# A change to a kernel

A Trainium2 kernel in raw Bass. Each change is traced through the code before it is run; then its result is given, and at the end why.

## The inputs

From the reference program:

~~~python
kernel_name = 'mk_xattn_ffn_d1_seqx_r4_8ee709'
~~~

The reference program's inputs, by name, type and shape:

~~~text
x: float32 [1, 2048, 256]
ctx_1024: float32 [1, 1601, 256]
mask_BxS2_ik0: int32 [1, 1601]
L0_xattn_Wq: float32 [256, 256]
L0_xattn_Wk: float32 [256, 256]
L0_xattn_Wv: float32 [256, 256]
L0_xattn_Wo: float32 [256, 256]
L0_xattn_Wg: float32 [256, 256]
L0_xattn_bg: float32 [256]
L0_ffn_gate_w: float32 [256, 8]
L0_ffn_w1: float32 [8, 256, 128]
L0_ffn_w2: float32 [8, 128, 256]
L0_ffn_w3: float32 [8, 256, 128]
~~~

## The kernel

This version passes the check below. Parts that the changes do not touch are left out, as marked.

~~~python
from contextlib import ExitStack
import numpy as np
import concourse.bass as bass
from concourse import mybir
F32 = mybir.dt.float32
BF16 = mybir.dt.bfloat16
F32R = mybir.dt.float32r
I32 = mybir.dt.int32
ALU = mybir.AluOpType
ACT = mybir.ActivationFunctionType
AX_X = mybir.AxisListType.X
P = 128
TOK, KEYS, D, H, DK = 2048, 1601, 256, 16, 16
E, HID = 8, 128
CH = 512
NC = TOK // CH
TPC = CH // P
NT = TOK // P
KT = (KEYS + P - 1) // P
KD = D // P
KP = 1602
G = H // 4
O_BANK = 7
ORDER = (1, 2, 3, 0)
POS = {c: p for p, c in enumerate(ORDER)}
NSLOT = 2
MASKED = -(2.0 ** 99)
FLOOR = -1.0e20
TINY = 1.0e-30
PASS = 1 / 2.4
READ_ACT, READ_DVE, SIGNAL, DRAIN = 50, 65, 30, 170
RELOAD, SWITCH, HOP, LOAD, PIECE = 107, 110, 2500, 9000, 3000
SPREAD = 0.6
AHEAD = 1000
TOLERANCE = 100
MOST = {"st": 3, "mx": 5}
PATIENCE = {"turn": 1000, "route": 3000, "project": 6000, "weights": 0, "feed": 4000}
EPS = 1e-5
VW = DK + 1
Y_BANKS = (5, 6)
Q_PARTS = (0, 0, 1)
K_PARTS = (0, 1, 0)
HALF = P // 2
HP = H // 2
GP = 2
ROW_MASK = len(Q_PARTS) * DK
ROW_MAX = ROW_MASK + 1
ROWS = ROW_MAX + 2
KEYS_OF = ((0, 1), (2,), (3,), ())
FIRST_M = (1, 0, 0, 0)
FIRST_TILE = (0, 8, 12, KT, KT)
ARRIVE = {"x": 5500, "wk": 6800, "wq": 8000, "wv": 12000, "wg": 18000, "ctx": (6800, 8500, 20000, 22000)}
def key_tiles(c):
    return min(TPC * (c + 1), KT)
def key_rows(j):
    return min(P, KEYS - P * j)
def chunk_keys(c):
    return min(CH, KEYS - CH * c)
def unit_width(n, j):
    return CH - max(0, P * (j - TPC * ORDER[n // G]))
def max_pieces(n):
    c, out = ORDER[n // G], []
    for qt in range(TPC):
        i = TPC * c + qt
        seen = min(P * (i + 1), KEYS)
        spans = [(0, min(seen, CH))]
        if seen > CH:
            pieces = -(-(seen - CH) // CH)
            width = -(-(seen - CH) // (2 * pieces)) * 2
            spans += [(min(CH + width * k, seen - width), width) for k in range(pieces)]
        for slot, (k0, w) in enumerate(spans):
            for h in range(4):
                out.append((qt, h, k0, w, i < KT and k0 + w == seen, slot))
    return out
def early(e):
    return POS[e[3]] == 0 if e[1] == "q" else e[3] in KEYS_OF[0]
def fast(e):
    return early(e) and e[2] == 0
def on_dve(e):
    return e[0] == "norm" and e[1] == 0 and POS[e[2]] == 0
# ... lines 81 to 87 left out
        select = {(w, k): [("sel", w, k, pair) for pair in range(4)] for w, k in (("k", 0), ("k", 1), ("q", c))}
# ... lines 89 to 95 left out
def router(c):
    return [("gT", c, 0), ("gT", c, 1), ("wo", c, 0), ("wo", c, 1), ("bn", 1, c), ("stat", 1, c),
            ("norm", 1, c), ("xT1", c, 0), ("xT1", c, 1), ("logits", c), ("rexp", c), ("rank0", c), ("rank1", c),
            ("rank", c), ("sT", c)]
# ... lines 100 to 115 left out
def finish(c):
    return [(kind, c, part) for part in range(2) for kind in ("yT", "out")]
def consumer(e):
    kind = e[0]
    if kind == "kq":
        return "dve" if early(e) else "act"
    if kind == "sel":
        return ("act", "dve")[e[3] % 2]
    if kind in ("v", "xT0", "st", "mT", "sT"):
        return "act"
    if kind in ("gT", "xT1"):
        return "act" if POS[e[1]] < NC - 1 else "dve"
    return "dve" if kind in ("gate", "mx", "oT", "wo", "logits", "a", "b", "yT") else None
def pe_time(e):
    kind = e[0]
    if kind == "kq":
        return 8 * PASS * (chunk_keys(e[3]) if e[1] == "k" else CH)
    if kind == "st":
        return PASS * unit_width(e[2], e[3]) + 25
    if kind == "mx":
        return PASS * max_pieces(e[1])[e[2]][3] + 25
    if kind == "pv":
        return 4 * PASS * unit_width(e[2], e[3]) + 60
    return {"sel": 460, "v": 860, "gate": 1720, "wo": 1720, "xT0": 450, "xT1": 450, "gT": 450, "oT": 450, "sT": 450, "mT": 230,
            "logits": 900, "a": 1380, "b": 1380, "y": 1400, "yT": 500}.get(kind, 0)
def read_time(e):
    kind, per = e[0], (1 / 1.2, READ_ACT) if consumer(e) == "act" else (1 / 0.96, READ_DVE)
    if kind == "kq":
        return (2 if consumer(e) == "act" else 1) * (per[0] * (chunk_keys(e[3]) if e[1] == "k" else CH) + per[1])
    if kind == "st":
        return per[0] * unit_width(e[2], e[3]) + per[1]
    if kind == "mx":
        return per[0] * max_pieces(e[1])[e[2]][3] + per[1]
    if kind in ("v", "logits"):
        return per[0] * D + per[1]
    return per[0] * CH + per[1] + (450 if kind == "oT" else 90 if kind in ("a", "b", "wo", "gate", "yT") else 0)
ALONE = {"bn": ("dve", 750), "stat": ("dve", 1350), "mred": ("dve", 170),
# ... lines 153 to 155 left out
THEN = {"stat": 1050, "mred": 1100, "mT": 2300, "xs": 2300, "ws": 2700, "h": 1200, "hl": 1200, "gm": 750, "norm": 2100}
def make_plan():
# ... lines 158 to 182 left out
    due, before = {}, 0.0
# ... lines 184 to 188 left out
    plan, places, done, others = [], {}, {}, {"pool": [(9500.0, -1, ("v_ones",))], "sp": []}
    lane, last, column, seen = [0.0, 0.0], 0.0, False, 0.0
# ... lines 191 to 193 left out
    def all_st(n):
        return [("st", last_unit[n], n, key_tiles(ORDER[n // G]) - 1, h) for h in range(4)]
    def needs(e):
        kind = e[0]
        if kind in ("bn", "stat", "norm"):
# ... lines 199 to 247 left out
        if kind in ("logits", "rexp", "rank0", "rank1", "rank", "sT"):
# ... lines 249 to 263 left out
        if kind in ("a", "b"):
# ... lines 265 to 279 left out
    def arrival(e):
        kind = e[0]
        if kind == "bn" and not e[1]:
            return ARRIVE["x"] if POS[e[2]] == 0 else 20000
        if kind == "kq":
            return ARRIVE["ctx"][e[3]] if e[1] == "k" else ARRIVE["wq"]
        return {"v": ARRIVE["wv"], "gate": ARRIVE["wg"]}.get(kind, 0)
    def start(e):
# ... lines 288 to 291 left out
        at = max([done[d] for d in needs(e)], default=0.0)
        at = max(at, arrival(e))
        if e in due and seen < due[e] and e not in done:
            return None
        if not pe_time(e):
            return at
        if e[0] == "kq":
            at = max(at, stage_free[kq_count % 2] - pe_time(e))
        if e[0] in ("st", "mx"):
            at = max(at, lane[half(e)], last + 4)
        else:
            at = max(at, *lane)
        if consumer(e):
            at = max(at, min(bank_free[b] for b in banks(e)) + SIGNAL)
        if e[0] in MOST:
            most = MOST[e[0]] if "maxima" in streams else 6
            held = sorted((bank_free[b] for b in range(7) if bank_user[b] and bank_user[b][0] == e[0]), reverse=True)
            if len(held) >= most:
                at = max(at, held[most - 1] + SIGNAL)
        if column != (e[0] == "pv"):
            at += SWITCH
        return at
    def banks(e):
        return range(5) if feeding else range(7)
    def serve(engine, at, cost):
        free[engine] = max(free[engine], at) + cost
        return free[engine]
    def on_pool(e, at):
        begin = max(free["pool"], at)
        others["pool"].append((begin, len(plan), e))
        return serve("pool", at, THEN[e[0]])
    def on_sp(e, at):
        others["sp"].append((at, len(plan), e))
    def alone(e, at):
        nonlocal loaded
        kind = e[0]
        if kind in ALONE:
# ... lines 329 to 331 left out
        if kind in THEN:
            at = on_pool(e, at) + 60
        elif kind in ("kload", "qload"):
            on_sp(e, at)
            loaded = max(loaded, at) + LOAD
            at = loaded + HOP
        elif kind == "sload":
            on_sp(e, at)
            at += PIECE
        elif kind in ("prologue_end", "out"):
# ... lines 342 to 344 left out
    def put(e, at):
        nonlocal last, column, norm, seen, kq_count
        plan.append(e)
        kind = e[0]
        if kind == "bn":
            norm = e[1:]
        elif kind in ("xT0", "xT1") and e[2] == 1:
            norm = None
        if kind == "mx":
            seen += pe_time(e) / total
        if not pe_time(e):
            done[e] = alone(e, at)
            return
        idle = at > max(last, *lane) + 1
        end = at + pe_time(e) + (RELOAD if idle else 0)
        if kind in ("st", "mx"):
            end += 100 if kind == "st" and e[3] >= TPC * ORDER[e[2] // G] else 166 if kind == "mx" and max_pieces(e[1])[e[2]][4] else 0
            lane[half(e)] = end
        else:
            lane[0] = lane[1] = end
        last, column = at, kind == "pv"
        done[e] = end + DRAIN
        engine = consumer(e)
        if engine:
            b = min(banks(e), key=lambda i: (bank_free[i], i))
            places[e] = (b, bank_user[b])
            at = done[e] + SIGNAL
            if kind == "kq":
                ring = kq_count % 2
                kq_index[e[1:]] = ring
                kq_count += 1
                at = serve("act", max(at, stage_free[ring]), 480) + 60
                if early(e):
                    at = serve("dve", at, 600)
                    over = at
                else:
                    at = serve("act", at, 480)
                    begin = max(free["pool"], at)
                    others["pool"].append((begin, len(plan), e))
                    over = serve("pool", at, 1300)
                if not fast(e):
                    on_sp(e, over)
                    over += HOP + 1500
# ... lines 388 to 394 left out
            if kind == "sel":
                stage_free[kq_index[(e[1], 0, e[2])]] = end
            elif kind == "mT":
                done[e] = on_pool(e, at) + 1900
# ... lines 399 to 403 left out
    def deadline(name, e, at):
        if name == "maxima" and e[1] >= G * (NC - 1):
            return first_at[e] + 5000
        if name in ("scores", "maxima") and consumer(e) and e[0] != "mT":
            return free[consumer(e)] - pe_time(e) - DRAIN - (AHEAD if name == "scores" else 0)
        if name == "values" and e[0] == "pv":
            more = sum(len(g) for g in streams["scores"] if g[0][1] <= e[1] + 1) if "scores" in streams else 0
            return free["act"] + more * 476 - pe_time(e) - 400
        if name == "project" and loads_made < 4:
            return first_at[e] + 500
        return first_at[e] + PATIENCE.get(name, 0)
    loads_made = 0
    feeding, first_at = False, {}
    while any(streams.values()):
        best = None
        for name, stream in streams.items():
            heads = stream[0]
            if name in ("scores", "maxima") and len(heads) > 1:
                heads = [next((e for e in heads if half(e) == k), None) for k in range(2)]
                heads = [e for e in heads if e]
            for e in heads[:2]:
                at = start(e)
                if at is None:
                    continue
                at = max(at, last)
                first_at.setdefault(e, at)
                key = (max(0, round((at - last) / TOLERANCE)), deadline(name, e, at))
                if best is None or key < best[0]:
                    best = (key, name, e, at)
        _, name, e, at = best
        streams[name][0].remove(e)
        if not streams[name][0]:
            del streams[name][0]
        if not streams[name]:
            del streams[name]
        if e == ("xs", ORDER[0]):
            feeding = True
        loads_made += e[0] in ("kload", "qload")
        put(e, at)
    return plan, units, places, {k: [e for _, _, e in sorted(v)] for k, v in others.items()}
def half(e):
    return (e[4] if e[0] == "st" else max_pieces(e[1])[e[2]][1]) % 2 if e[0] in ("st", "mx") else 0
def build(nc, x, ctx_t, mask, wq_t, wk_t, wv_t, wo_t, wg_t, bg, gate_w, w1, w2, w3, out):
    plan, units, places, others = make_plan()
    item_at = {}
    for engine in ("act", "dve"):
        item_at.update({e: i for i, e in enumerate([e for e in plan if consumer(e) == engine])})
    kq_at = {e: i for i, e in enumerate([e for e in plan if e[0] == "kq"])}
    kq_list = list(kq_at)
    norm_at = {e[1:]: i for i, e in enumerate([e for e in plan if e[0] == "norm"])}
    last_unit = {n: u for u, (n, _) in enumerate(units)}
    last_st = {e[1]: e for e in plan if e[0] == "st"}
    first_mx = {e[1]: e for e in reversed(plan) if e[0] == "mx"}
    first_of = {e[2]: e for e in reversed(plan) if e[0] == "st"}
    first_st = next(e for e in plan if e[0] == "st")
    last_sel = [e for e in plan if e[0] == "sel"][-1]
    first_sel = next(e for e in plan if e[0] == "sel")
    last_mx = {e[1]: e for e in plan if e[0] == "mx"}
    early = [e for e in plan if e[0] in ("kq", "v", "xT0", "gate", "sel")]
    early_of = {engine: [e for e in early if consumer(e) == engine][-1] for engine in ("act", "dve")}
    sel_of = {engine: [e for e in plan if e[0] == "sel" and consumer(e) == engine][-1] for engine in ("act", "dve")}
    feed_at = {e[1:]: i for i, e in enumerate([e for e in plan if e[0] == "y"])}
    keys_done = G * (NC - 1) - 1
    with ExitStack() as ctx:
        def sb(name, shape, dt, stack=ctx):
            return stack.enter_context(nc.sbuf_tensor(name, shape, dt))
        def sem(name):
            return ctx.enter_context(nc.semaphore(name))
        def scratch(name, shape, dt):
            return nc.dram_tensor(name, shape, dt, kind="Internal").ap()
        k_parts = scratch("k_parts", (2, D, KEYS), F32)
        q_parts = scratch("q_parts", (2, D, TOK), F32)
        s_dram = scratch("s_dram", (E, TOK), F32)
# ... lines 477 to 484 left out
        with ExitStack() as attention:
            kaug1 = sb("kaug1", [P, HP, KP - CH], F32R, attention)
        w_hi = sb("w_hi", [P, E, 3, D], F32R)
        x_hi = sb("x_hi", [P, 2, KD, CH], F32R)
        u_even = sb("u_even", [P, CH], F32)
        sb("spare", [P, HP * (KP - CH) - E * 3 * D - 2 * KD * CH - CH], F32)
        o_sb = sb("o_sb", [P, CH], F32)
        att_sb = sb("att_sb", [P, TPC, D], F32)
        att_t = sb("att_t", [P, KD, CH], F32)
        xn_sb = sb("xn_sb", [P, TPC, D], F32)
        wo_sb = sb("wo_sb", [P, KD, D], F32)
        gw_sb = sb("gw_sb", [P, KD, E], F32)
        ident = sb("ident", [P, P], F32)
        eye_b = sb("eye_b", [P, 3, P], BF16)
        tri_b = sb("tri_b", [P, 3, P], BF16)
        lower = sb("lower", [P, E, E], F32)
        pmax = sb("pmax", [P, 2, TPC, 4, 4], F32)
        rmax = sb("rmax", [P, 2, TPC * 4], F32)
        nmax = sb("nmax", [P, 2, TPC * 4], F32)
        nmax_b = sb("nmax_b", [P, 2, TPC, 2, 2, GP], BF16)
        m_row = sb("m_row", [8, CH], F32R)
        stat6 = sb("stat6", [P, TPC, 6], F32)
        stat2 = sb("stat2", [P, TPC, 2], F32)
        var_e = sb("var_e", [P, TPC], F32)
        rstd = sb("rstd", [P, TPC], F32)
        minus_half = sb("minus_half", [P, TPC], F32)
        rsum = sb("rsum", [P, TPC, 4], F32)
        rinv = sb("rinv", [P, TPC, 4], F32)
        r_max = sb("r_max", [P, TPC], F32)
        r_log = sb("r_log", [P, TPC, E], F32)
        r_exp = sb("r_exp", [P, TPC, E], F32)
        r_sum = sb("r_sum", [P, TPC], F32)
        r_inv = sb("r_inv", [P, TPC], F32)
        r_prob = sb("r_prob", [P, TPC, E], F32)
        r_gt, r_eq = (att_t[:, a, 0:TPC * E * E].rearrange("p (t i j) -> p t i j", t=TPC, i=E) for a in (0, 1))
        r_rank = sb("r_rank", [P, TPC, E], F32)
        scale_sb = sb("scale_sb", [P, TPC, E], F32)
        sT_sb = sb("sT_sb", [E, CH], F32)
        with ExitStack() as early:
            ctx_sb = sb("ctx_sb", [P, KD, KEYS], F32, early)
            wq_sb = sb("wq_sb", [P, KD, D], F32, early)
            wk_sb = sb("wk_sb", [P, KD, D], F32, early)
            wv_sb = sb("wv_sb", [P, KD, D], F32, early)
            wg_sb = sb("wg_sb", [P, KD, D], F32, early)
            xn_t = sb("xn_t", [P, KD, CH], F32, early)
            bg_sb = sb("bg_sb", [P, D], F32, early)
            stage = [sb(f"stage{s}", [P, 2, CH], F32R, early) for s in range(2)]
            rest = sb("rest", [P, CH], F32, early)
            spot = sb("spot", [P, 32], F32, early)
        with ExitStack() as raw:
            w_sb = sb("w_sb", [P, E, 3, D], F32, raw)
        w_lo = sb("w_lo", [P, E, 3, D], F32R)
        u_sb = (u_even, sb("u_odd", [P, CH], F32))
# ... lines 538 to 550 left out
        vflat = vaug[:, 0:KT * H * VW].rearrange("p (t h w) -> p t h w", t=KT, h=H)
        ident_b = eye_b[:, 1, :]
        psum = {i: ctx.enter_context(nc.psum_tensor(f"bank{i}", [P, CH], F32)) for i in range(8)}
        def bank_of(e):
            return psum[places[e][0]]
        def keys_at(b, rows, hp, k0, w):
            side = kaug0[b:b + rows, hp, k0:k0 + w] if k0 < CH else kaug1[b:b + rows, hp, k0 - CH:k0 - CH + w]
            return side
        def made(e):
            return (act_full if consumer(e) == "act" else dve_full), item_at[e] + 1
        def taken(e):
            return (act_read if consumer(e) == "act" else dve_read), item_at[e] + 1
        ld = {k: sem(f"ld_{k}") for k in ("wk", "wq", "wv", "wg", "bg", "wo", "gw", "mask", "w1", "w3", "w2")}
        ld_ctx = [sem(f"ld_ctx{i}") for i in range(NC)]
        ld_x = [sem(f"ld_x{i}") for i in range(NC)]
        consts = sem("consts")
        aug_src = sem("aug_src")
        spot_ready = sem("spot_ready")
# ... lines 569 to 572 left out
        pmax_set = sem("pmax_set")
# ... lines 574 to 576 left out
        dve_full = sem("dve_full")
        dve_read = sem("dve_read")
        hi_ready = sem("hi_ready")
        lo_ready = sem("lo_ready")
# ... lines 581 to 591 left out
        m_landed = [sem(f"m_landed{i}") for i in range(4)]
# ... lines 593 to 612 left out
        def xn_user(i):
            second, c = next(k for k, at in norm_at.items() if at == i)
            return ("xT1" if second else "xT0", c, 1)
        def sel_dst(e):
            _, what, c, pair = e
            if what == "q":
                return qaug[:, 0, pair, :]
            return kaug0[:, pair, :] if c == 0 else kaug1[:, pair, CH * (c - 1):CH * c]
        def lower_part(engine, e):
            i, (_, what, m, c) = kq_at[e], e
            w = min(CH, KEYS - CH * c) if what == "k" else CH
            parts = stage[i % 2]
            engine.wait_ge(hi_ready, i + 1)
            if consumer(e) == "act":
                engine.wait_ge(*taken(e))
            left = rest[:, 0:w] if consumer(e) == "act" else bank_of(e)[:, 0:w]
            return engine.tensor_tensor(parts[:, 1, 0:w], left, parts[:, 0, 0:w], ALU.subtract)
        def lower_made(e):
            if consumer(e) == "dve":
                return taken(e)
            return lo_ready, sum(1 for other, i in kq_at.items() if consumer(other) == "act" and i <= kq_at[e])
        def parts_left(e):
            i = kq_at[e]
            return parts_out[i % 2], 16 * sum(1 for o, k in kq_at.items() if not fast(o) and k % 2 == i % 2 and k <= i)
        @block.sync
        def _(sp):
            def tiles(w):
                return w.rearrange("(a p) n -> p a n", p=P)
            def keys_in(c):
                k0, k1 = CH * c, min(CH * (c + 1), KEYS)
                sp.dma_start(ctx_sb[:, :, k0:k1], tiles(ctx_t)[:, :, k0:k1]).then_inc(ld_ctx[c], 16)
            def weights_in(name, dst, src):
                sp.dma_start(dst[:, :, :], tiles(src)).then_inc(ld[name], 16)
            def rows_in(c):
                xv = x.rearrange("(t p) d -> p t d", p=P)
                sp.dma_start(x_sb[:, TPC * c:TPC * (c + 1), :], xv[:, TPC * c:TPC * (c + 1), :]).then_inc(ld_x[c], 16)
# ... lines 649 to 655 left out
            for half in range(2):
                b = HALF * half + ROW_MASK
                for dst, k0, w in ((kaug0[b:b + 3, 4:HP, :], 0, CH), (kaug1[b:b + 3, 4:HP, :], CH, KP - CH),
                                   (kaug1[b:b + 3, 0:4, CH:KP - CH], 2 * CH, KP - 2 * CH)):
                    sp.dma_start(dst.bitcast(F32), aug_rows[:, k0:k0 + w].bitcast(F32).unsqueeze(1).to_broadcast([3, 4, w])).then_inc(aug_k, 16)
                sp.dma_start(qaug[b:b + 1, 0, 4:HP, :].bitcast(F32),
                             ones_row.bitcast(F32).unsqueeze(1).to_broadcast([1, 4, CH])).then_inc(aug_q, 16)
# ... lines 663 to 670 left out
            for e in others["sp"]:
# ... lines 672 to 680 left out
                elif kind in ("kload", "qload"):
# ... lines 682 to 686 left out
                    if what == "q" and p == 1:
# ... lines 688 to 690 left out
                        for half in range(2):
                            b = HALF * half + ROW_MASK
                            sp.dma_start(qaug[b:b + 1, 1, :, :].bitcast(F32),
                                         kaug0[ROW_MAX:ROW_MAX + 1, 4:5, :].bitcast(F32).to_broadcast([1, HP, CH])).then_inc(aug_q, 16)
                    if what == "q" and p >= 2:
                        sp.wait_ge(*made(last_st[last_unit[G * (p - 1) - 1]]))
# ... lines 697 to 711 left out
                elif kind == "prologue_end":
                    for engine in ("act", "dve"):
                        sp.wait_ge(*taken(early_of[engine]))
                    for s in range(2):
                        sp.wait_ge(*parts_left([o for o in kq_list if not fast(o) and kq_at[o] % 2 == s][-1]))
                    for part, name, src in ((0, "w1", w1), (1, "w3", w3)):
                        dst = w_sb[:, :, part, :].rearrange("p e (a h) -> p e a h", a=KD)
# ... lines 719 to 722 left out
                elif kind == "sT":
                    c = e[1]
                    sp.wait_ge(*taken(e))
                    sp.dma_start(s_dram[:, CH * c:CH * (c + 1)], sT_sb[:, :]).then_inc(s_stored[c], 16)
                elif kind == "sload":
                    _, c, ex = e
# ... lines 729 to 743 left out
        def _(pool):
            def select(dst, src, pattern, base, mult, op, fill):
                return pool.affine_select(out=dst, in_=src, compare_op=op, fill=fill, base=base,
                                          pattern=pattern, channel_multiplier=mult)
            pool.memset(aug_rows.bitcast(F32), 1.0).then_inc(aug_src, 1)
            pool.memset(ones_all.bitcast(F32), 1.0).then_inc(aug_src, 1)
            pool.memset(ident[:, :], 0.0).then_inc(consts, 1)
            pool.memset(minus_half[:, :], -0.5).then_inc(consts, 1)
            pool.memset(sel[:, :, :].bitcast(F32), 0.0).then_inc(sel_ready, 1)
            pool.memset(mark[:, :, :].bitcast(F32), 0.0).then_inc(sel_ready, 1)
            pool.wait_ge(consts, 2)
            select(ident[:, :], ident[:, :], [[-1, P]], 0, 1, ALU.not_equal, 1.0).then_inc(consts, 1)
            marks = mark[:, :, :].bitcast(F32).rearrange("p a (b r) -> p a b r", b=2)
            pool.wait_ge(sel_ready, 2)
            pool.memset(marks[:, 0, :, ROW_MASK:ROW_MAX], 1.0).then_inc(sel_ready, 1)
            pool.memset(marks[:, 1, :, ROW_MAX:ROWS], 1.0).then_inc(sel_ready, 1)
            pool.wait_ge(spot_ready, 1)
            places_of = sel[:, :, :].rearrange("p s (b r d) -> p s b r d", b=2, r=HALF // DK)
            own = spot[:, :].rearrange("p (b d) -> p b d", b=2)
            for s, parts in ((0, K_PARTS), (2, Q_PARTS)):
                for part in range(2):
                    for r in (r for r in range(len(parts)) if parts[r] == part):
                        pool.tensor_copy(places_of[:, s + part, :, r, :], own).then_inc(sel_ready, 1)
            pool.memset(eye_b[:, :, :], 0.0).then_inc(consts, 1)
            pool.memset(tri_b[:, :, :], 0.0).then_inc(consts, 1)
            pool.memset(lower[:, :, :], 1.0).then_inc(consts, 1)
            pool.wait_ge(consts, 6)
            for i in range(3):
                select(eye_b[:, i, :], eye_b[:, i, :], [[-1, P]], HALF * (i - 1), 1, ALU.not_equal, 1.0).then_inc(consts, 1)
                select(tri_b[:, i, :], tri_b[:, i, :], [[-1, P]], HALF * (i - 1), 1, ALU.is_ge, MASKED).then_inc(consts, 1)
            select(lower[:, :, :], lower[:, :, :], [[1, E], [-1, E]], 0, 0, ALU.is_gt, 0.0).then_inc(consts, 1)
            norms = 0
            for e in others["pool"]:
                kind = e[0]
                if kind == "v_ones":
                    pool.memset(vaug[:, :], 1.0).then_inc(v_ones, 1)
                elif kind == "stat":
                    norms += 1
                    pool.wait_ge(var_ready, norms)
                    if norms > 1:
                        pool.wait_ge(xn_ready, norms - 1)
                    pool.tensor_tensor(rstd[:, :], var_e[:, :], minus_half[:, :], ALU.pow).then_inc(rstd_ready, 1)
# ... lines 786 to 822 left out
                elif kind == "mred":
# ... lines 824 to 827 left out
                    if n >= 2:
                        pool.wait_ge(*taken(("mT", n - 2)))
                    pool.tensor_scalar(nmax[:, s, :], rmax[:, s, :], FLOOR, -1.0, ALU.max, ALU.mult).then_inc(nm_step, 1)
                    pool.wait_ge(nm_step, 2 * n + 1)
                    pool.tensor_copy(nmax_b[:, s, :, :, 0, :], view).then_inc(nm_step, 1)
                    pool.wait_ge(nm_step, 2 * n + 2)
                    pool.tensor_tensor(nmax_b[:, s, :, :, 1, :], view, nmax_b[:, s, :, :, 0, :], ALU.subtract).then_inc(nm_ready, 1)
                elif kind == "mT":
                    n = e[1]
                    p, g = n // G, n % G
                    pool.wait_ge(*taken(e))
                    for half in range(2):
                        for part in range(2):
                            row, at = HALF * half + ROW_MAX + part, 4 * half + GP * part
                            pool.dma_start(qaug[row:row + 1, p % 2, GP * g:GP * (g + 1), :].bitcast(F32),
                                         m_row[at:at + GP, :].bitcast(F32)).then_inc(m_landed[n % 4], 16)
                elif kind == "gm":
                    n = e[1]
                    p, g = n // G, n % G
                    c = ORDER[p]
                    view = att_sb[:, :, 64 * g:64 * (g + 1)]
                    pool.wait_ge(*taken(("oT", n)))
                    pool.wait_ge(gate_ready, p + 1)
                    pool.tensor_tensor(view, view,
                                       gate_sb[:, c, :].rearrange("p (t d) -> p t d", t=TPC)[:, :, 64 * g:64 * (g + 1)],
                                       ALU.mult).then_inc(gated, 1)
        @block.scalar
        def _(act):
            xv = x.rearrange("(t p) d -> p t d", p=P)
            c = ORDER[0]
            act.dma_start(x_sb[:, TPC * c:TPC * (c + 1), :], xv[:, TPC * c:TPC * (c + 1), :]).then_inc(ld_x[c], 16)
# ... lines 859 to 861 left out
            act.dma_start(bg_sb[:, :], bg.partition_broadcast(P)).then_inc(ld["bg"], 16)
            for e in plan:
                kind = e[0]
                if kind == "kq":
# ... lines 866 to 933 left out
                elif kind == "mT":
                    n = e[1]
                    act.wait_ge(*made(e))
                    if n:
                        act.wait_ge(m_landed[(n - 1) % 4], 64 * ((n - 1) // 4 + 1))
                    act.activation(m_row[:, :], bank_of(e)[0:8, 0:CH // 2].bitcast(BF16), ACT.Copy).then_inc(act_read, 1)
                elif kind == "sT":
                    c = e[1]
                    act.wait_ge(*made(e))
                    if POS[c]:
                        act.wait_ge(s_stored[ORDER[POS[c] - 1]], 16)
                    act.activation(sT_sb[:, :], bank_of(e)[0:E, :], ACT.Copy).then_inc(act_read, 1)
                elif kind == "rexp":
                    c = e[1]
# ... lines 948 to 980 left out
        def _(dve):
            steps = [0]
            def step(ins):
                ins.then_inc(dve_step, 1)
                steps[0] += 1
                dve.wait_ge(dve_step, steps[0])
            dve.memset(pmax[:, :, :, :, :], MASKED).then_inc(pmax_set, 1)
            dve.wait_ge(pmax_set, 1)
            dve.wait_ge(ld["mask"], 64)
            dve.wait_ge(aug_src, 2)
            for pair in range(4):
                row, w = 32 * pair, 2 * CH if pair else KEYS
                dve.tensor_scalar(idle_rows[row:row + 1, 0:w], mask_i[row:row + 1, 0:w], 0, MASKED,
                                  ALU.is_equal, ALU.mult).then_inc(bias_ready, 1)
            dve.wait_ge(consts, 3)
            dve.tensor_reduce(spot[:, :], ident[:, :].rearrange("p (a j) -> p j a", a=4), AX_X, ALU.add).then_inc(spot_ready, 1)
            norms = 0
            for e in plan:
# ... lines 999 to 1002 left out
                if kind == "kq" and consumer(e) == "dve":
                    lower_part(dve, e).then_inc(dve_read, 1)
                elif kind == "sel" and consumer(e) == "dve":
                    dve.tensor_copy(sel_dst(e), bank[:, :]).then_inc(dve_read, 1)
                elif kind == "bn":
                    _, second, c = e
                    if not second:
                        dve.wait_ge(ld_x[c], 16)
                    else:
# ... lines 1012 to 1015 left out
                elif kind == "stat":
# ... lines 1017 to 1024 left out
                    step(last)
                    dve.tensor_scalar(var_e[:, :], stat2[:, :, 1], EPS, None, ALU.add).then_inc(var_ready, 1)
                elif kind == "norm" and on_dve(e):
                    c = e[2]
# ... lines 1029 to 1033 left out
                elif kind == "xT1" and consumer(e) == "dve":
                    _, c, half = e
                    dve.wait_ge(gated, G * (POS[c] + 1))
                    dst = gate_sb[:, c, :].rearrange("p (a t q) -> p t a q", a=KD, q=P)[:, 2 * half:2 * half + 2, :, :]
                    dve.tensor_copy(dst, bank[:, :].rearrange("p (t a q) -> p t a q", t=2, a=KD)).then_inc(dve_read, 1)
                elif kind == "gT" and consumer(e) == "dve":
                    _, c, half = e
                    dve.wait_ge(*made(("wo", ORDER[POS[c] - 1], 1)))
                    dst = att_t[:, :, :].rearrange("p a (t q) -> p t a q", q=P)[:, 2 * half:2 * half + 2, :, :]
                    dve.tensor_copy(dst, bank[:, :].rearrange("p (t a q) -> p t a q", t=2, a=KD)).then_inc(dve_read, 1)
                elif kind == "gate":
                    _, c, half = e
                    if (POS[c], half) == (0, 0):
                        dve.wait_ge(ld["bg"], 16)
                    dve.tensor_tensor(gate_sb[:, c, CH * half:CH * (half + 1)].rearrange("p (t d) -> p t d", t=2),
                                      bank[:, :].rearrange("p (t d) -> p t d", t=2),
                                      bg_sb[:, :].unsqueeze(1).to_broadcast([P, 2, D]), ALU.add).then_inc(dve_read, 1)
                elif kind == "mx":
                    _, n, k = e
                    qt, h, k0, w, _, slot = max_pieces(n)[k]
                    dve.tensor_reduce(pmax[:, n % 2, qt, h, slot:slot + 1], bank[:, 0:w], AX_X,
                                      ALU.max).then_inc(dve_read, 1)
                elif kind == "mred":
                    n = e[1]
                    dve.wait_ge(*taken(last_mx[n]))
                    if n >= 2:
                        dve.wait_ge(nm_ready, n - 1)
                    dve.tensor_reduce(rmax[:, n % 2, :], pmax[:, n % 2, :, :, :].rearrange("p t h k -> p (t h) k"), AX_X,
                                      ALU.max).then_inc(mx_reduced, 1)
                elif kind == "oT":
                    n = e[1]
                    p, g = n // G, n % G
                    view = bank[:, :].rearrange("p (t h w) -> p t h w", t=TPC, h=4)
                    step(dve.tensor_scalar(rsum[:, :, :], view[:, :, :, DK], TINY, None, ALU.max))
                    step(dve.reciprocal(rinv[:, :, :], rsum[:, :, :]))
                    if g == 0 and p:
                        dve.wait_ge(*made(("gT", ORDER[p - 1], 1)))
                    dve.tensor_tensor(att_sb[:, :, 64 * g:64 * (g + 1)].rearrange("p t (h d) -> p t h d", h=4),
                                      view[:, :, :, 0:DK], rinv[:, :, :].unsqueeze(3).to_broadcast([P, TPC, 4, DK]),
                                      ALU.mult).then_inc(dve_read, 1)
                elif kind == "wo":
                    _, c, half = e
                    t0 = TPC * c + 2 * half
                    view = x_sb[:, t0:t0 + 2, :]
                    dve.tensor_tensor(view, bank[:, :].rearrange("p (t d) -> p t d", t=2), view,
                                      ALU.add).then_inc(dve_read, 1)
                elif kind == "logits":
                    c = e[1]
                    view = bank[:, 0:TPC * E].rearrange("p (t e) -> p t e", t=TPC)
                    step(dve.tensor_reduce(r_max[:, :], view, AX_X, ALU.max))
                    dve.tensor_tensor(r_log[:, :, :], view, r_max[:, :].unsqueeze(2).to_broadcast([P, TPC, E]),
                                      ALU.subtract).then_inc(r_log_ready, 1)
                    dve.wait_ge(r_log_ready, POS[c] + 1)
                    dve.memset(r_sum[:, :], 0.0).then_inc(dve_read, 1)
                elif kind == "rank0":
                    c = e[1]
                    dve.wait_ge(r_exp_ready, POS[c] + 1)
                    dve.wait_ge(*taken(("logits", c)))
                    step(dve.tensor_reduce(r_sum[:, :], r_exp[:, :, :], AX_X, ALU.add))
                    step(dve.reciprocal(r_inv[:, :], r_sum[:, :]))
                    step(dve.tensor_tensor(r_prob[:, :, :], r_exp[:, :, :],
                                           r_inv[:, :].unsqueeze(2).to_broadcast([P, TPC, E]), ALU.mult))
                elif kind == "rank1":
                    c = e[1]
                    dve.wait_ge(*made(("wo", c, 1)))
                    four = [P, TPC, E, E]
                    other = r_prob[:, :, :].unsqueeze(2).to_broadcast(four)
                    own = r_prob[:, :, :].unsqueeze(3).to_broadcast(four)
                    dve.tensor_tensor(r_gt[:, :, :, :], other, own, ALU.is_gt).then_inc(dve_step, 1)
                    dve.tensor_tensor(r_eq[:, :, :, :], other, own, ALU.is_equal).then_inc(dve_step, 1)
                    steps[0] += 2
                    dve.wait_ge(dve_step, steps[0])
                elif kind == "rank":
                    c = e[1]
                    four = [P, TPC, E, E]
                    dve.wait_ge(consts, 13)
                    step(dve.tensor_tensor(r_eq[:, :, :, :], r_eq[:, :, :, :],
                                           lower[:, :, :].unsqueeze(1).to_broadcast(four), ALU.mult))
                    step(dve.tensor_tensor(r_gt[:, :, :, :], r_gt[:, :, :, :], r_eq[:, :, :, :], ALU.add))
                    step(dve.tensor_reduce(r_rank[:, :, :], r_gt[:, :, :, :], AX_X, ALU.add))
                    if POS[c]:
                        dve.wait_ge(*made(("sT", ORDER[POS[c] - 1])))
                    dve.scalar_tensor_tensor(out=scale_sb[:, :, :], in0=r_rank[:, :, :], scalar=1.5,
                                             in1=r_prob[:, :, :], op0=ALU.is_lt, op1=ALU.mult).then_inc(scale_ready, 1)
                elif kind == "a":
                    _, c, ex = e
                    i = feed_at[(c, ex)]
                    dve.wait_ge(s_landed[ex], 16 * (POS[c] + 1))
                    if i >= 2:
                        dve.wait_ge(h_ready, i - 1)
                    dve.tensor_tensor(u_sb[i % 2][:, :], bank[:, :], scale_bc[:, ex, :], ALU.mult).then_inc(dve_read, 1)
                elif kind == "b":
                    _, c, ex = e
                    i = feed_at[(c, ex)]
                    if i >= 2:
                        dve.wait_ge(h_lo_ready, i - 1)
                    dve.tensor_tensor(v_sb[:, i % 2, :], bank[:, :], scale_bc[:, ex, :], ALU.mult).then_inc(dve_read, 1)
                elif kind == "yT":
                    _, c, part = e
                    t0 = TPC * c + 2 * part
                    view = x_sb[:, t0:t0 + 2, :]
                    dve.tensor_tensor(view, bank[:, :].rearrange("p (t d) -> p t d", t=2), view, ALU.add).then_inc(dve_read, 1)
        @block.tensor
        def _(pe):
            def make(e):
                was = places[e][1]
                if was:
                    pe.wait_ge(*taken(was))
                return bank_of(e)
            def contract(dst, lhs, rhs):
                for a in range(KD):
                    last = pe.matmul(dst, lhs(a), rhs(a), start=(a == 0), stop=(a == KD - 1))
                return last
            for e in plan:
# ... lines 1148 to 1164 left out
                elif kind == "sel":
# ... lines 1166 to 1172 left out
                    if pair == 0:
                        pe.wait_ge(hi_ready, i + 1)
                        pe.wait_ge(*lower_made(of))
                    bank, rows, s = make(e)[:, :], slice(32 * pair, 32 * pair + 32), 0 if what == "k" else 2
                    for part in range(2):
                        pe.matmul(bank, sel[rows, s + part, :], stage[i % 2][rows, part, :], start=(part == 0), stop=False)
                    one = slice(32 * pair, 32 * pair + 1)
                    if what == "k":
                        pe.matmul(bank, mark[one, 0, :], idle_rows[one, CH * c:CH * (c + 1)], start=False, stop=False)
                    pe.matmul(bank, mark[one, 1 if what == "k" else 0, :], ones_all[one, :], start=False, stop=True).then_inc(made(e)[0], 1)
                elif kind == "v":
                    t = e[1]
# ... lines 1185 to 1190 left out
                elif kind in ("xT0", "xT1"):
                    _, c, half = e
                    first = kind == "xT0"
                    if first and POS[c] == 0:
                        pe.wait_ge(consts, 3)
                    pe.wait_ge(xn_ready, norm_at[(0 if first else 1, c)] + 1)
                    bank = make(e)
# ... lines 1198 to 1201 left out
                    last.then_inc(made(e)[0], 1)
                elif kind == "gate":
                    _, c, half = e
                    if (POS[c], half) == (0, 0):
                        pe.wait_ge(ld["wg"], 16)
                    bank = make(e)
                    for t in range(2):
                        tile = P * (2 * half + t)
                        last = contract(bank[:, D * t:D * (t + 1)], lambda a: xn_t[:, a, tile:tile + P],
                                        lambda a: wg_sb[:, a, :])
                    last.then_inc(dve_full, 1)
                elif kind == "mx":
                    _, n, k = e
                    p, g = n // G, n % G
                    c = ORDER[p]
                    qt, h, k0, w, diagonal, _ = max_pieces(n)[k]
                    if e == first_mx[n]:
                        if n == 0:
                            pe.wait_ge(consts, 13)
                            for engine in ("act", "dve"):
                                pe.wait_ge(*taken(sel_of[engine]))
                        if g == 2 * (1 - min(p, 1)):
                            pe.wait_ge(q_landed[p], 32 * len(Q_PARTS))
                            if KEYS_OF[p]:
                                pe.wait_ge(k_landed[p], 32 * len(K_PARTS) * len(KEYS_OF[p]))
                        if n == 2:
                            pe.wait_ge(aug_k, 96)
                            pe.wait_ge(aug_q, 32)
                        if n == G:
                            pe.wait_ge(aug_q, 64)
                    bank = make(e)
                    d = P * (TPC * c + qt) - k0
                    hp, side = 2 * g + h // 2, h % 2
                    b = HALF * side
                    last = pe.matmul(bank[:, 0:w], qaug[b:b + ROW_MAX, p % 2, hp, P * qt:P * (qt + 1)],
                                     keys_at(b, ROW_MAX, hp, k0, w), start=True, stop=not diagonal)
                    if diagonal:
                        for a in range(2):
                            last = pe.matmul(bank[:, d:w], eye_b[b:b + HALF, a + 1 - side, :],
                                             tri_b[b:b + HALF, a + 1 - side, 0:w - d], start=False, stop=(a == 1))
                    last.then_inc(dve_full, 1)
                elif kind == "mT":
                    n = e[1]
                    pe.wait_ge(nm_ready, n + 1)
                    bank = make(e)[0:8, 0:CH // 2].bitcast(BF16)
                    for t in range(TPC):
                        last = pe.transpose(bank[:, P * t:P * (t + 1)],
                                            nmax_b[:, n % 2, t, :, :, :].rearrange("p b a r -> p (b a r)"), ident_b)
                    last.then_inc(act_full, 1)
                elif kind == "st":
                    _, u, n, j, h = e
                    p, g = n // G, n % G
                    c = ORDER[p]
                    off = max(0, P * (j - TPC * c))
                    r = key_rows(j)
                    hp, side = 2 * g + h // 2, h % 2
                    b = HALF * side
                    if e == first_of[n]:
                        pe.wait_ge(m_landed[n % 4], 64 * (n // 4 + 1))
                    diagonal = j >= TPC * c
                    bank = make(e)
                    last = pe.matmul(bank[0:r, off:CH], keys_at(b, ROWS, hp, P * j, r),
                                     qaug[b:b + ROWS, p % 2, hp, off:CH], start=True, stop=not diagonal)
                    if diagonal:
                        for a in range(2):
                            q0 = off + HALF * a
                            last = pe.matmul(bank[0:r, q0:q0 + HALF], tri_b[b:b + HALF, a + 1 - side, 0:r],
                                             eye_b[b:b + HALF, a + 1 - side, HALF * a:HALF * (a + 1)],
                                             start=False, stop=(a == 1))
                    last.then_inc(act_full, 1)
                elif kind == "pv":
                    _, u, n, j = e
                    c, g = ORDER[n // G], n % G
                    off = max(0, P * (j - TPC * c))
                    r = key_rows(j)
                    if j == 0 and n >= 1:
# ... lines 1278 to 1371 left out
def kernel(x, ctx_1024, mask_BxS2_ik0, L0_xattn_Wq, L0_xattn_Wk, L0_xattn_Wv, L0_xattn_Wo, L0_xattn_Wg, L0_xattn_bg,
# ... lines 1373 to 1393 left out
    args = [nc.dram_tensor(k, a.shape, mybir.dt.from_np(a.dtype), kind="ExternalInput").ap() for k, a in arrays.items()]
    out = nc.dram_tensor("out", (TOK, D), F32, kind="ExternalOutput").ap()
# ... lines 1396 to 1399 left out
~~~

## The check

Each version is built for the chip and then run in the instruction-level simulator with its race detector on. The run must end, and the outputs must be finite and agree with the reference within bounds. A version can fail by a data race, a semaphore race, a deadlock, NaN or inf, wrong values, a read of memory that it has not written, or a refusal by the build. The simulator fills memory that was never written with NaN and refuses most reads of bytes that still belong to an earlier tile.

## Change 1, to the kernel above

~~~diff
--- before.py
+++ after.py
@@ -358,7 +358,7 @@
         idle = at > max(last, *lane) + 1
         end = at + pe_time(e) + (RELOAD if idle else 0)
         if kind in ("st", "mx"):
-            end += 100 if kind == "st" and e[3] >= TPC * ORDER[e[2] // G] else 166 if kind == "mx" and max_pieces(e[1])[e[2]][4] else 0
+            end += 100 if kind == "st" and e[3] >= TPC * ORDER[e[2] // G] else 0
             lane[half(e)] = end
         else:
             lane[0] = lane[1] = end
@@ -458,6 +458,7 @@
     first_st = next(e for e in plan if e[0] == "st")
     last_sel = [e for e in plan if e[0] == "sel"][-1]
     first_sel = next(e for e in plan if e[0] == "sel")
+    first_diagonal = next(e for e in plan if e[0] == "mx" and max_pieces(e[1])[e[2]][4])
     last_mx = {e[1]: e for e in plan if e[0] == "mx"}
     early = [e for e in plan if e[0] in ("kq", "v", "xT0", "gate", "sel")]
     early_of = {engine: [e for e in early if consumer(e) == engine][-1] for engine in ("act", "dve")}
@@ -497,12 +498,14 @@
         ident = sb("ident", [P, P], F32)
         eye_b = sb("eye_b", [P, 3, P], BF16)
         tri_b = sb("tri_b", [P, 3, P], BF16)
+        causal = sb("causal", [P, CH], BF16)
         lower = sb("lower", [P, E, E], F32)
         pmax = sb("pmax", [P, 2, TPC, 4, 4], F32)
         rmax = sb("rmax", [P, 2, TPC * 4], F32)
         nmax = sb("nmax", [P, 2, TPC * 4], F32)
         nmax_b = sb("nmax_b", [P, 2, TPC, 2, 2, GP], BF16)
-        m_row = sb("m_row", [8, CH], F32R)
+        rows = sb("rows", [P, CH], F32)
+        m_row, sT_sb = rows[0:8, :], rows[32:32 + E, :]
         stat6 = sb("stat6", [P, TPC, 6], F32)
         stat2 = sb("stat2", [P, TPC, 2], F32)
         var_e = sb("var_e", [P, TPC], F32)
@@ -519,7 +522,6 @@
         r_gt, r_eq = (att_t[:, a, 0:TPC * E * E].rearrange("p (t i j) -> p t i j", t=TPC, i=E) for a in (0, 1))
         r_rank = sb("r_rank", [P, TPC, E], F32)
         scale_sb = sb("scale_sb", [P, TPC, E], F32)
-        sT_sb = sb("sT_sb", [E, CH], F32)
         with ExitStack() as early:
             ctx_sb = sb("ctx_sb", [P, KD, KEYS], F32, early)
             wq_sb = sb("wq_sb", [P, KD, D], F32, early)
@@ -767,7 +769,9 @@
             pool.memset(eye_b[:, :, :], 0.0).then_inc(consts, 1)
             pool.memset(tri_b[:, :, :], 0.0).then_inc(consts, 1)
             pool.memset(lower[:, :, :], 1.0).then_inc(consts, 1)
-            pool.wait_ge(consts, 6)
+            pool.memset(causal[:, :], 0.0).then_inc(consts, 1)
+            pool.wait_ge(consts, 7)
+            select(causal[:, CH - P:CH], causal[:, CH - P:CH], [[-1, P]], 0, 1, ALU.is_ge, MASKED).then_inc(consts, 1)
             for i in range(3):
                 select(eye_b[:, i, :], eye_b[:, i, :], [[-1, P]], HALF * (i - 1), 1, ALU.not_equal, 1.0).then_inc(consts, 1)
                 select(tri_b[:, i, :], tri_b[:, i, :], [[-1, P]], HALF * (i - 1), 1, ALU.is_ge, MASKED).then_inc(consts, 1)
@@ -840,7 +844,7 @@
                         for part in range(2):
                             row, at = HALF * half + ROW_MAX + part, 4 * half + GP * part
                             pool.dma_start(qaug[row:row + 1, p % 2, GP * g:GP * (g + 1), :].bitcast(F32),
-                                         m_row[at:at + GP, :].bitcast(F32)).then_inc(m_landed[n % 4], 16)
+                                         m_row[at:at + GP, :]).then_inc(m_landed[n % 4], 16)
                 elif kind == "gm":
                     n = e[1]
                     p, g = n // G, n % G
@@ -1050,9 +1054,16 @@
                                       bg_sb[:, :].unsqueeze(1).to_broadcast([P, 2, D]), ALU.add).then_inc(dve_read, 1)
                 elif kind == "mx":
                     _, n, k = e
-                    qt, h, k0, w, _, slot = max_pieces(n)[k]
-                    dve.tensor_reduce(pmax[:, n % 2, qt, h, slot:slot + 1], bank[:, 0:w], AX_X,
-                                      ALU.max).then_inc(dve_read, 1)
+                    qt, h, k0, w, diagonal, slot = max_pieces(n)[k]
+                    most = pmax[:, n % 2, qt, h, slot:slot + 1]
+                    if diagonal:
+                        if n == 0 and e == first_diagonal:
+                            dve.wait_ge(consts, 15)
+                        end = CH - P + k0 + w - P * (TPC * ORDER[n // G] + qt)
+                        dve.tensor_tensor_reduce(bank[:, 0:w], bank[:, 0:w], causal[:, end - w:end], 1.0, 2 * MASKED,
+                                                 ALU.add, ALU.max, most).then_inc(dve_read, 1)
+                    else:
+                        dve.tensor_reduce(most, bank[:, 0:w], AX_X, ALU.max).then_inc(dve_read, 1)
                 elif kind == "mred":
                     n = e[1]
                     dve.wait_ge(*taken(last_mx[n]))
@@ -1106,7 +1117,7 @@
                 elif kind == "rank":
                     c = e[1]
                     four = [P, TPC, E, E]
-                    dve.wait_ge(consts, 13)
+                    dve.wait_ge(consts, 15)
                     step(dve.tensor_tensor(r_eq[:, :, :, :], r_eq[:, :, :, :],
                                            lower[:, :, :].unsqueeze(1).to_broadcast(four), ALU.mult))
                     step(dve.tensor_tensor(r_gt[:, :, :, :], r_gt[:, :, :, :], r_eq[:, :, :, :], ALU.add))
@@ -1214,10 +1225,10 @@
                     _, n, k = e
                     p, g = n // G, n % G
                     c = ORDER[p]
-                    qt, h, k0, w, diagonal, _ = max_pieces(n)[k]
+                    qt, h, k0, w, _, _ = max_pieces(n)[k]
                     if e == first_mx[n]:
                         if n == 0:
-                            pe.wait_ge(consts, 13)
+                            pe.wait_ge(consts, 15)
                             for engine in ("act", "dve"):
                                 pe.wait_ge(*taken(sel_of[engine]))
                         if g == 2 * (1 - min(p, 1)):
@@ -1230,15 +1241,10 @@
                         if n == G:
                             pe.wait_ge(aug_q, 64)
                     bank = make(e)
-                    d = P * (TPC * c + qt) - k0
                     hp, side = 2 * g + h // 2, h % 2
                     b = HALF * side
                     last = pe.matmul(bank[:, 0:w], qaug[b:b + ROW_MAX, p % 2, hp, P * qt:P * (qt + 1)],
-                                     keys_at(b, ROW_MAX, hp, k0, w), start=True, stop=not diagonal)
-                    if diagonal:
-                        for a in range(2):
-                            last = pe.matmul(bank[:, d:w], eye_b[b:b + HALF, a + 1 - side, :],
-                                             tri_b[b:b + HALF, a + 1 - side, 0:w - d], start=False, stop=(a == 1))
+                                     keys_at(b, ROW_MAX, hp, k0, w), start=True, stop=True)
                     last.then_inc(dve_full, 1)
                 elif kind == "mT":
                     n = e[1]
~~~

### Trace

1. Hunks in order.
 - `put`: the 166 added to `end` for a diagonal `mx` goes. This is planner arithmetic only (`lane`, hence plan order and `places`).
 - `first_diagonal`: a new plan lookup.
 - `causal` [P, 512] BF16 is added. `m_row` [8, CH] F32R and `sT_sb` [E, CH] become views of a new `rows` [P, CH] F32, partitions 0–7 and 32–39.
 - The old `sT_sb` allocation is deleted.
 - Pool: a memset and a select on `causal`, each incrementing `consts`; the wait moves from 6 to 7.
 - Pool `mT`: the DMA source drops its bitcast.
 - DVE `mx`: diagonal pieces use `tensor_tensor_reduce` with `causal`, writing the bank and `pmax`.
 - DVE `rank` and PE `mx`: `consts` 13 becomes 15.
 - PE `mx`: the two mask matmuls go and `stop=True`.

2. Planner. `end` shrinks for diagonal `mx`, so order and banks may shift. Could this break a count? `build` derives `item_at`, `kq_at`, `last_mx`, `first_mx` and `places` from whatever plan comes out, and DVE, PE and ACT each walk that same plan. The bodies of `start` and `needs` are partly left out, but the dependencies there are not touched. No constant in the printed waits depends on the 166.

3. Space. `causal` adds 1024 bytes per partition. `rows` takes 2048, which replaces `m_row` at 2048 and `sT_sb` at 2048. The net change is minus 1024 bytes. The overlay of `kaug1` by `w_hi` to `spare` lies before these allocations, so its relative layout holds.

4. `consts` values. Old order: ident 1, minus_half 2, ident select 3, eye 4, tri 5, lower 6, then six selects to 12 and lower to 13. New order: eye 4, tri 5, lower 6, causal memset 7, wait 7, causal select 8, six selects to 14, lower 15. The printed users that need everything, PE at `n == 0` and DVE `rank`, wait for 15. Users of the value 3 (DVE `spot`, PE `xT0`) need only the ident select, and everything up to it is unchanged. The in-place select reads the memset's bytes after `pool.wait_ge(consts, 7)`, which matters because the Trainium skill says consecutive Pool instructions are not a barrier between cores. That wait covers it.

5. Mask contents. The select uses pattern `[[-1, P]]`, base 0, multiplier 1, `is_ge`, fill MASKED. So `causal[p, 384 + j]` is 0 for j ≤ p and −2^99 for j > p, a power of two that BF16 holds exactly. Columns 0 to 383 are 0 from the memset. The removed matmuls added `tri_b` with the same sense: key j beyond query p is masked.

6. Index check. `end = CH - P + k0 + w - P*i`, with i = 4c + qt.
 - First trip, n = 0, c = 1, qt = 0: i = 4, seen = 640, one extra piece, width = 128, k0 = 512. Then end = 384 + 640 − 512 = 512, slice 384:512. Correct.
 - Middle, i = 8: seen 1152, two pieces of 320, the last k0 = 832. end = 384 + 1152 − 1024 = 512, slice 192:512. The diagonal column d = 1024 − 832 = 192 meets causal column 384. Correct.
 - i = 11: width 512, k0 = 1024, slice 0:512. In bounds.
 - i = 12: seen = 1601, three pieces of width 364, the last k0 = 1237. end = 384 + 1601 − 1536 = 449, slice 85:449. d = 299, and 85 + 299 = 384. Correct.
 - Last chunk in order, c = 0, qt = 0: w = 128, k0 = 0, end = 512, slice 384:512. qt = 3: w = 512, slice 0:512.
 - i = 13 to 15 are not diagonal because of `i < KT`.
 No slice starts below 0 or ends beyond 512, and every byte is written.

7. New DVE operands. in0 is the bank in PSUM, F32; in1 is `causal` in SBUF, BF16; out is the same bank, F32; the reduction lands in `pmax`, SBUF F32. Are two PSUM inputs taken? No, only one, so the skill's rule that a second PSUM input reads as zeros does not apply. Is the PSUM write legal? The output is a 4-byte dtype, which VectorE may write. Is it in place with overlap trouble? Input and output address the same elements at the same offset, and a PSUM operand excludes the two-port mode. With one SBUF input, the cross-quadrant hang does not arise either.

8. The argument order `(out, in0, in1, 1.0, 2*MASKED, ADD, MAX, most)` reads as scale, initial value, op0, op1, accumulator. The Trainium skill does not say what the builder's signature is; nothing printed contradicts it. The initial value −2^100 does not exceed a doubly masked score (about −2^100), and `FLOOR` clamps everything below −1e20 afterwards, so the result agrees with the old reduction.

9. Ordering of the extra write. The bank is now written by DVE as well. Does the next PE user wait? `make(e)` waits `taken(was)`, which is `dve_read`, and that increment sits on the `tensor_tensor_reduce` itself, so both its read and write are released together. `start=True` on the next matmul overwrites, and the skill says VectorE writes leave `has_written` alone, so stale values cannot accumulate. `mred` waits `taken(last_mx[n])`, which covers the accumulator write into `pmax`.

10. `causal` read before it is written? DVE waits `consts` 15 at `first_diagonal` if that item has n = 0. The PE also waits 15 before the first `mx` matmul, and DVE cannot reach a diagonal piece before the PE has filled its bank (the DVE wait for it lies in lines 999–1002, left out). DVE order follows the plan, so later pieces come after the explicit wait.

11. PE `mx`. One matmul now has `start=True, stop=True`, and `last` carries the `dve_full` increment. No wait went with the removed matmuls; `eye_b` and `tri_b` remain in use by `st` and `mT`, behind the same PE wait at 15. All 128 query rows and w columns are written, so DVE reads no untouched PSUM.

12. `rows` views. ACT `mT` writes partitions 0–7 as F32 from a BF16 bank; the values are BF16, so losing the F32R type changes no bits. The DMA now has F32 source and F32 destination, no cast. ACT `sT` reads bank partitions 0–7 and writes 32–39, a start on a quadrant boundary; `idle_rows` and `mark` already start operands at 32·pair. Could `m_row` and `sT_sb` traffic collide? The partitions are disjoint, and each keeps its own wait (`m_landed`, `s_stored`). In the PE block, `rows` is a local slice name inside that function; the DVE, Pool and ACT uses go by `m_row` and `sT_sb`, bound before the blocks. `keys_at` takes `rows` as a parameter. No clash.

13. Weighing. No fault survives. The riskiest new access is the DVE write into the score bank, closed by `pe.wait_ge(*taken(was))` against the increment on that same instruction. What remains open is the builder's acceptance of `tensor_tensor_reduce` and of the ACT output at partition 32. The forecast is that this version passes, with a build refusal as the main alternative.

Verdict before the run: it passes the check (chance of passing: 83 in 100).

### Result

The version passed the check. It also gave the right result on a Trainium2 chip.

## Why change 1 passed

A near version failed with a data race:

~~~text
RaceCondition: Single-core race (core 0)
WRITE(masked) without proper synchronization with prior op WRITE(masked) which is DVE instruction #35, but this WRITE is only synchronized with DVE instructions through #29.
Prior Instruction I-3187 : DVE TENSOR_TENSOR_REDUCE_ADD_MAX wait:S[consts]>=15 out=[dt.bfloat16@masked_set:[[512, 128], [1, 128]], dt.float32@pmax_set+1:[[128, 128], [1, 1]]] in=[dt.float32@bank2_set:[[512, 128], [1, 128]], dt.bfloat16@causal_set+384:[[512, 128], [1, 128]], -1267650600228229400000000000000, 1] isa_opcode=174 verify=True op_name=TENSOR_TENSOR_REDUCE_ADD_MAX rd1_en=True subdim=0 shape=CustomDveShape.TTSS imm2=0.0 row=1 perf_max=0 stateful=False 
[cut]
~~~

From that version to this one:

~~~diff
--- before.py
+++ after.py
@@ -500,5 +500,4 @@
         tri_b = sb("tri_b", [P, 3, P], BF16)
         causal = sb("causal", [P, CH], BF16)
-        masked = sb("masked", [P, CH], BF16)
         lower = sb("lower", [P, E, E], F32)
         pmax = sb("pmax", [P, 2, TPC, 4, 4], F32)
@@ -1062,5 +1061,5 @@
                             dve.wait_ge(consts, 15)
                         end = CH - P + k0 + w - P * (TPC * ORDER[n // G] + qt)
-                        dve.tensor_tensor_reduce(masked[:, 0:w], bank[:, 0:w], causal[:, end - w:end], 1.0, 2 * MASKED,
+                        dve.tensor_tensor_reduce(bank[:, 0:w], bank[:, 0:w], causal[:, end - w:end], 1.0, 2 * MASKED,
                                                  ALU.add, ALU.max, most).then_inc(dve_read, 1)
                     else:
~~~

`tensor_tensor_reduce` stores its elementwise result as well as the maximum. Where that result goes was the place most easily broken.

Here it goes to `bank[:, 0:w]`, the piece's own PSUM bank. `.then_inc(dve_read, 1)` sits on that instruction, and PE's `make(e)` runs `pe.wait_ge(*taken(was))` before refilling the bank. The next DVE write there acts on PE's new data, which PE announces by `last.then_inc(dve_full, 1)`. DVE's wait for that is probably in the left-out dispatch lines. So two DVE writes of one bank are separated by a PE handshake.

The near version sent the result to one shared `masked` tile. No reader existed and no wait ordered the two writers in the message. The message reports WRITE(masked) against an earlier WRITE(masked), DVE instruction #35, while the later write was synchronized only through #29. The earlier one is I-3187, `TENSOR_TENSOR_REDUCE_ADD_MAX`, with `masked_set` 128 wide as output and `bank2_set` as input. The later instruction is cut, likely another diagonal `mx` piece.

The deciding rule comes from the message: DVE queue order alone does not order two writes of the same bytes. Whether that overlap harms a chip was not run. The VectorE page says a held-back next op starts after the pipe drains, but denies this makes a same-engine read-after-write safe.

The trace in hindsight. Step 9 decided it: "both its read and write are released together" names the bank handshake that the near version's `masked` lacked.

Step 12 has one false detail: "the DVE, Pool and ACT uses go by `m_row` and `sT_sb`". No printed DVE line uses either name; the printed users are ACT, Pool and SP, whose DMA reads `sT_sb[:, :]`. Its conclusion stands. Step 4 gives a reason that does not apply: the memset and the select on `causal` both cover all 128 partitions, so each Pool core reads only what it wrote itself, and the skill's warning is about partitions that a different core wrote. The wait is there all the same.

Step 8 rested on a guess about argument order. The message's operands (bank and `causal_set+384` in, −2^100 and 1, `pmax_set+1` out) and the pass settle it. The build also accepted ACT's output at partition 32, step 13's other doubt. Step 10 rested on the left-out DVE wait, as does the DVE half of the handshake above, which step 9 does not trace; step 2 on partly left-out planner code.

To carry over. When a reduction is replaced by a VectorE instruction that also stores its elementwise result, find what orders successive writes of that output. A shared scratch tile nobody reads still needs a wait or an explicit drain between writers under the race detector, while a bank already handed over by semaphores brings such a wait.
